# A change to a kernel

A Trainium2 kernel in Tile. Each change is traced through the code before it is run; then its result is given, and at the end why.

## The inputs

From the reference program:

~~~python
kernel_name = 'mk_gnn_preln_d4_gnn_r16_1c521f'
~~~

The reference program's inputs, by name, type and shape:

~~~text
x: float32 [3125, 256]
src: int32 [103125]
dst: int32 [103125]
edge_attr_18: float32 [103125, 18]
edge_attr_64: float32 [103125, 64]
edge_type_8: int32 [103125]
edge_weight: float32 [103125]
L0_gnn_Wqkv: float32 [256, 512]
L0_gnn_bqkv: float32 [512]
L0_gnn_Wk_rpe: float32 [18, 128]
L0_gnn_bk_rpe: float32 [128]
L0_gnn_Wq_rpe: float32 [18, 128]
L0_gnn_bq_rpe: float32 [128]
L1_gnn_Wq: float32 [256, 256]
L1_gnn_bq: float32 [256]
L1_gnn_Wk: float32 [256, 256]
L1_gnn_bk: float32 [256]
L1_gnn_Wv: float32 [256, 256]
L1_gnn_bv: float32 [256]
L1_gnn_We: float32 [64, 32]
L1_gnn_be: float32 [32]
L1_gnn_Wo: float32 [256, 256]
L1_gnn_bo: float32 [256]
L1_gnn_ln1_g: float32 [256]
L1_gnn_ln1_b: float32 [256]
L1_gnn_ln2_g: float32 [256]
L1_gnn_ln2_b: float32 [256]
L1_gnn_W1: float32 [256, 1024]
L1_gnn_b1: float32 [1024]
L1_gnn_W2: float32 [1024, 256]
L1_gnn_b2: float32 [256]
L1_gnn_alpha: float32 [1]
L1_gnn_beta: float32 [1]
L2_gnn_weight: float32 [8, 256, 256]
L2_gnn_gamma: float32 [256]
L2_gnn_beta: float32 [256]
L3_gnn_W: float32 [256, 256]
L3_gnn_attn_l: float32 [4, 64]
L3_gnn_attn_r: float32 [4, 64]
L3_gnn_bias: float32 [256]
~~~

## The kernel

This version passes the check below. Parts that the changes do not touch are left out, as marked.

~~~python
import numpy as np
import concourse.bacc as bacc
import concourse.bass as bass
import concourse.tile as tile
from concourse import mybir
from concourse.bass_utils import run_bass_kernel_spmd
F32 = mybir.dt.float32
F32R = mybir.dt.float32r
BF16 = mybir.dt.bfloat16
I32 = mybir.dt.int32
I16 = mybir.dt.int16
AF = mybir.ActivationFunctionType
OP = mybir.AluOpType
AX = mybir.AxisListType
PSUM = bass.MemoryType.PSUM
DRAM = bass.MemoryType.DRAM
N, E, D = 3125, 103125, 256
NB, B = 125, 25
CT = 34
CAP = 128 * CT
EP = E + CAP
HT = 806
BIG = 1.0e30
EW = 128 * 840
RW = 400
def run(steps):
    while True:
        try:
            next(steps)
        except StopIteration as e:
            return e.value
class Active:
    def __init__(self):
        self.steps = []
    def add(self, steps, first=False):
        self.steps.insert(0 if first else len(self.steps), steps)
    def advance(self):
        for a in list(self.steps):
            if next(a, 0) is not None:
                self.steps.remove(a)
class Gnn:
    def __init__(self, tc, I, O):
        self.tc, self.nc, self.I, self.O = tc, tc.nc, I, O
# ... lines 44 to 47 left out
    def rstd(self, pool, mv, P=NB, tag=""):
# ... lines 49 to 54 left out
        yield from self.pause(3)
# ... lines 56 to 58 left out
    def pause(self, n):
        for _ in range(n):
            yield
# ... lines 62 to 72 left out
    def transpose(self, pool, ps, x, name, gb=None, tag="tp"):
# ... lines 74 to 77 left out
        yield from self.pause(2)
# ... lines 79 to 101 left out
    def bcast_row(self, t, src):
        P, n = t.shape
        self.nc.sync.dma_start(t, bass.AP(tensor=src.tensor, offset=src.offset, ap=[[0, P], [1, n]]))
# ... lines 105 to 111 left out
    def run(self, upto=4):
        tc, nc = self.tc, self.nc
        with self.pool("const", 1) as self.c, self.pool("dram", 1, DRAM) as self.d:
            self.constants()
            self.memory()
            with (self.pool("pa", 1) as a, self.pool("pw", 2) as w, self.pool("tl", 3) as l,
                  self.pool("pps", 1, PSUM) as ps, self.pool("pp", 2, PSUM) as pp):
                self.prologue(a, w, ps)
                self.l0_tables(a, l, pp)
            flag = nc.values_load(self.flag[0:1, 0:1], min_val=0, max_val=1)
            with tc.If(flag > 0) as cmp:
                self.general()
            with cmp.Else():
                self.l0_edges()
                self.l0_attend()
                if upto > 1:
                    self.l1()
                if upto > 2:
                    self.l2()
                if upto > 3:
                    self.l3()
                else:
                    self.nc.sync.dma_start(self.O["out"], (self.X1, self.X2, self.X3)[upto - 1])
    def constants(self):
# ... lines 136 to 156 left out
        self.rp_dst = c.tile([1, B + 1], I32, name="rp_dst")
# ... lines 158 to 161 left out
    def memory(self):
        d = self.d
        self.T0kv = d.tile([N, 2, 384], F32, name="T0kv")
        self.T0q = d.tile([N, 3, 128], BF16, name="T0q")
        self.R = d.tile([EP, RW], F32, name="R")
        self.EAS = d.tile([2, 19, EW], F32, name="EAS")
# ... lines 168 to 193 left out
    def offset(self, row, b, eng=None):
        eng = eng or self.nc.sync
        if len(self.behind) > 1 and eng is self.nc.sync:
            with self.tc.issue_after(self.behind[-2].ins):
                return eng.value_load(row[0:1, b:b + 1], min_val=0, max_val=E)
        return eng.value_load(row[0:1, b:b + 1], min_val=0, max_val=E)
# ... lines 200 to 203 left out
    def prologue(self, a, w, ps):
        tc, nc, I = self.tc, self.nc, self.I
# ... lines 206 to 228 left out
        nc.vector.tensor_copy(self.rp_dst, pr)
# ... lines 230 to 232 left out
        for b in range(B):
            eng = nc.sync if b % 2 else nc.scalar
            win = bass.ds(self.offset(self.rp_dst, b, eng), CAP)
# ... lines 236 to 239 left out
        eas = [self.EAS[k].rearrange(flat).rearrange("(p c) -> p c", p=128) for k in range(2)]
        n = 19 * EW // 128 // 8
        for j in range(8):
# ... lines 243 to 246 left out
            for k in range(2):
                nc.gpsimd.dma_start(eas[k][:, j * n:(j + 1) * n], y[:, k].bitcast(F32))
# ... lines 249 to 291 left out
        for k, rp, bd in ((1, self.rp_dst, self.BD), (2, self.rp_src, self.BS)):
            cn = a.tile([1, B], F32, name="cn%d" % k)
            nc.vector.tensor_sub(cn, rp[:, 1:], rp[:, :B])
            nc.vector.tensor_scalar(cn, cn, CAP + 0.5, 0.0, op0=OP.is_gt, op1=OP.add,
# ... lines 296 to 321 left out
        for t in range(CT):
            nc.scalar.dma_start(self.R[E + t * 128:E + (t + 1) * 128], z)
# ... lines 324 to 348 left out
            q = a.tile([CT, B, 128], BF16, name=nm)
            for b0 in range(0, B, 4):
                n = min(4, B - b0)
                p = ps.tile([CT, 4, 128], F32, name="pr")
                for i in range(n):
                    nc.tensor.transpose(p[:, i], t[:, b0 + i], self.ident)
                nc.scalar.copy(q[:, b0:b0 + n], p[:, :n])
            nc.sync.dma_start(r.rearrange("b t p -> t b p"), q)
    def l0_tables(self, a, l, pp):
        nc, I = self.nc, self.I
        w0 = a.tile([128, 2, 512], F32, name="w0")
        self.load_w(w0, I["L0_gnn_Wqkv"])
        b0 = a.tile([1, 512], F32, name="b0")
        nc.sync.dma_start(b0, I["L0_gnn_bqkv"].rearrange("(o n) -> o n", o=1))
        for b in range(B):
            sl = slice(b * NB, (b + 1) * NB)
            x = l.tile([NB, D], F32, name="x")
            nc.sync.dma_start(x, I["x"][sl])
            h = l.tile([NB, D], F32, name="h")
            run(self.norm(l, x, h, AF.Relu))
            hT = run(self.transpose(l, pp, h, "hT"))
            p = pp.tile([NB, 512], F32, name="p")
            nc.tensor.matmul(p, lhsT=self.ones[0:1, :NB], rhs=b0, start=True, stop=False)
            for k in range(2):
                nc.tensor.matmul(p, lhsT=hT[:, k], rhs=w0[:, k], start=False, stop=k == 1)
            kv2 = l.tile([NB, 2, 384], F32R, name="kv2")
            self.split(kv2, p[:, 128:])
            q3 = l.tile([NB, 3, 128], BF16, name="q3")
            self.split3(l, q3, p[:, :128], 8.0 ** -0.5)
            nc.sync.dma_start(self.T0kv[sl], kv2.bitcast(F32))
            nc.scalar.dma_start(self.T0q[sl], q3)
    def rows_of(self, pool, rows, b, t0, t1, name, bufs=None):
        r = pool.tile([NB, (t1 - t0) * 128], BF16, name=name, bufs=bufs)
        self.nc.sync.dma_start(r, bass.AP(tensor=rows.tensor, offset=rows.offset + (b * CT + t0) * 128,
                                          ap=[[0, NB], [1, (t1 - t0) * 128]]))
        return r
    def onehot_edges(self, eng, o, ids, t0, t1):
        n = t1 - t0
        eng.tensor_tensor(
            o, ids[:, t0:t1, None].to_broadcast([128, n, NB]),
            self.iota_f[:, None, :NB].to_broadcast([128, n, NB]), op=OP.is_equal)
        return o
    def onehot_act(self, pool, neg, t0, t1, name):
        nc = self.nc
        o = pool.tile([128, t1 - t0, NB], F32, name=name)
        for t in range(t0, t1):
            nc.scalar.activation(o[:, t - t0], self.iota_f[:, :NB], AF.Abs, bias=neg[:, t:t + 1])
        nc.scalar.activation(o, o, AF.Relu, bias=self.ones[:, 0:1], scale=-1.0)
        return o
    def l0_edges(self):
        tc, nc, I = self.tc, self.nc, self.I
        G = CT // 2
        with (self.pool("e0", 1) as c, self.pool("ew", 2) as w, self.pool("er", 3) as w3,
              self.pool("erow", 9) as rw, self.pool("eps", 2, PSUM) as ps, self.pool("eps1", 1, PSUM) as ps1,
              tc.manual_schedule()):
            rpe = c.tile([19, 256], F32, name="rpe")
            nc.sync.dma_start(rpe, I["rpe"])
            rp2 = c.tile([128, 2, 256], F32R, name="rp2")
            zr = c.tile([128, 512], F32, name="zr")
            nc.vector.memset(zr, 0.0)
            nc.vector.tensor_copy(rp2.rearrange("p k n -> p (k n)"), zr)
            nc.vector.tensor_copy(rp2[0:19, 0], rpe)
            nc.vector.tensor_copy(rp2[32:51, 0], rpe)
            nc.vector.tensor_sub(rp2[0:19, 1], rpe, rp2[0:19, 0].bitcast(F32))
            nc.vector.tensor_sub(rp2[32:51, 1], rpe, rp2[0:19, 0].bitcast(F32))
            eas = [c.tile([128, CAP], F32R, name="eas%d" % i) for i in range(2)]
            for e in eas:
                nc.vector.tensor_copy(e.rearrange("p (a n) -> p a n", n=256),
                                      zr[:, None, :256].to_broadcast([128, 17, 256]))
            e64 = [c.tile([65, CAP], F32, name="e64%d" % i) for i in range(2)]
            We = c.tile([65, 32], F32, name="We")
            nc.sync.dma_start(We, I["We"])
            keep = c.tile([128, B, CT + 1], F32, name="keep")
            nc.vector.memset(keep, 1.0)
            nc.vector.memset(keep[:, :, 0], 0.0)
            mask = c.tile([128, 128], BF16, name="mask")
            nc.vector.tensor_scalar(mask, self.iota_f, self.iota_p, -2.0, op0=OP.is_le, op1=OP.mult)
            nit = c.tile([128, NB, CT], BF16, name="nit")
            nc.gpsimd.iota(nit, pattern=[[1, NB], [0, CT]], base=0, channel_multiplier=0,
                           allow_small_or_imprecise_dtypes=True)
# ... lines 429 to 451 stand in the diff
                    h = slice(i * CAP // 2, (i + 1) * CAP // 2)
                    nc.vector.tensor_scalar(ohl[:, h], ohl[:, h], self.iota_p[:NB], None, op0=OP.is_equal)
                    yield
                oh = w.tile([128, B, CT], BF16, name="oh")
                nc.vector.tensor_tensor(oh, hi[:, b, None].to_broadcast([128, B, CT]), nit[:, :B], op=OP.is_equal)
                yield
                m2 = m2s[b] = c.tile([128, 2, CT, B], F32, name="m2")
                active.add(earlier(b, oh))
                ol = c.tile([128, NB, CT], BF16, name="ol")
                for i in range(5):
                    h = slice(i * B, (i + 1) * B)
                    nc.vector.tensor_tensor(ol[:, h], lo[:, b, None].to_broadcast([128, B, CT]), nit[:, h],
                                            op=OP.is_equal)
                    yield
                Xn = c.tile([NB, B, CT + 1], F32, name="Xn")
                for g in range(2):
                    p = ps1.tile([128, 17, B], F32, name="sm", bufs=2)
                    for u in range(17):
                        t = g * 17 + u
                        nc.tensor.matmul(p[:NB, u], lhsT=ol[:, :, t], rhs=oh[:, :, t], start=True, stop=True)
                        if u % 6 == 5:
                            yield
                    yield from self.pause(2)
                    nc.scalar.copy(Xn[:, :, 1 + g * 17:18 + g * 17].rearrange("p h t -> p t h"), p[:NB])
                nc.vector.tensor_copy(Xn[:, :, 0], Xs[b - 1][:, :, CT] if b else self.S0)
                yield
                X = Xs[b] = w.tile([NB, B, CT + 1], F32, name="X")
                f = "p h t -> p (h t)"
                nc.vector.tensor_tensor_scan(X.rearrange(f), keep[:NB].rearrange(f), Xn.rearrange(f), 0.0,
                                             op0=OP.mult, op1=OP.add)
                yield from self.pause(2)
                Xp = w.tile([NB, 2, B, CT + 1], BF16, name="Xs")
                nc.scalar.copy(Xp[:, 0], X)
                yield from self.pause(2)
                nc.vector.tensor_sub(Xp[:, 1], X, Xp[:, 0])
                yield from self.pause(2)
                for g in range(2):
                    p = ps1.tile([128, 17, B], F32, name="sm", bufs=2)
                    for u in range(17):
                        t = g * 17 + u
                        o = ohl[:, t * 128:(t + 1) * 128]
                        for k in range(2):
                            nc.tensor.matmul(p[:, u], lhsT=o, rhs=Xp[:, k, :, t], start=k == 0, stop=k == 1)
                        if u % 3 == 2:
                            yield
                    yield from self.pause(1)
# ... lines 498 to 504 stand in the diff
                rk = w.tile([128, 2, CT], F32, name="rk")
                for k in range(2):
                    nc.vector.reduce_sum(rk[:, k], m2[:, k], axis=AX.X)
                    yield
                nc.vector.tensor_add(rk[:, 0], rk[:, 0], rk[:, 1])
                yield
                poss[b] = w.tile([128, CT], I32, name="pos")
                nc.vector.tensor_add(poss[b], rk[:, 0], bad[:, b])
            def earlier(b, oh):
                ohl, m2 = ohls[b], m2s[b]
                last = None
                for t0 in range(0, CT, 4):
                    n = min(4, CT - t0)
                    p = ps1.tile([128, 4, 128], F32, name="eq")
                    for i in range(n):
                        o = ohl[:, (t0 + i) * 128:(t0 + i + 1) * 128]
                        nc.tensor.matmul(p[:, i], lhsT=o, rhs=o, start=True, stop=False)
                        nc.tensor.matmul(p[:, i], lhsT=self.identb, rhs=mask, start=False, stop=True)
                    yield
                    yield
                    if last:
                        nc.vector.tensor_mul(*last)
                    m = w3.tile([128, 4, 128], BF16, name="m")
                    nc.scalar.activation(m[:, :n], p[:, :n], AF.Relu)
                    yield
                    yield
                    q = ps1.tile([128, 17, B], F32, name="sm", bufs=2)
                    for i in range(n):
                        nc.tensor.matmul(q[:, i], lhsT=m[:, i], rhs=oh[:, :, t0 + i], start=True, stop=True)
                    last = (m2[:, 0, t0:t0 + n], q[:, :n], oh[:, :, t0:t0 + n].rearrange("p h t -> p t h"))
                yield
                yield
# ... lines 537 to 543 stand in the diff
                    p = ps1.tile([128, 4, 32], F32, name="ep")
                    for i in range(n):
                        nc.tensor.matmul(p[:, i], lhsT=e64[b % 2][:, t0 + i::CT], rhs=We, start=True, stop=True)
                    yield from self.pause(3)
                    nc.scalar.copy(ep[:, t0:t0 + n], p[:, :n])
                    yield from self.pause(2)
                nc.sync.dma_start(self.EPD[b], ep)
            def onehot(k, part):
                b, g = divmod(k, G)
                if g % 4 == 0:
                    n = min(8, CT - 2 * g) * 128
                    if part == 0:
                        hot[k] = self.rows_of(w3, self.DLR, b, 2 * g, 2 * g + n // 128, "ohr", 4)
                    else:
                        oht = w3.tile([NB, n], F32R, name="oht")
                        nc.vector.tensor_scalar(oht, hot[k], self.iota_p[:NB], None, op0=OP.is_equal)
                        hot[k] = oht
            def project(k, u, part):
                b, g = divmod(k, G)
                if u == 0 and part == 0:
                    ps_[k] = ps.tile([128, 2, 512], F32, name="p")
                p, t = ps_[k], 2 * g + u
                if part == 0:
                    for h in range(2):
                        nc.tensor.matmul(p[:, u, 0:256], lhsT=eas[b % 2][:, t::CT], rhs=rp2[:, h], start=h == 0,
                                         stop=False, skip_group_check=True)
                else:
                    i = t % 8 * 128
                    for h in range(2):
                        nc.tensor.matmul(p[:, u, 128:512], lhsT=hot[k - g % 4][:, i:i + 128], rhs=kvs[b][:, h],
                                         start=False, stop=h == 1, skip_group_check=True)
            def row(k, part):
                if part == 0:
                    rows[k] = [rw.tile([128, 2, RW], F32, name="row")]
                    nc.scalar.copy(rows[k][0][:, :, 0:384], ps_[k][:, :, 128:512])
                elif part == 1:
                    rows[k].append(w.tile([128, 2, 128], F32, name="qk"))
                    nc.vector.tensor_mul(rows[k][1], ps_.pop(k)[:, :, 0:128], rows[k][0][:, :, 0:128])
                else:
                    nc.vector.reduce_sum(rows[k][0][:, :, 384:400],
                                         rows[k][1].rearrange("p t (h d) -> p t h d", h=16), axis=AX.X)
            def scatter(k, u):
                b, g = divmod(k, G)
                t = 2 * g + u
                i = nc.gpsimd.indirect_dma_start(
                    out=self.R, out_offset=bass.IndirectOffsetOnAxis(ap=poss[b][:, t:t + 1], axis=0),
                    in_=rows[k][0][:, u], in_offset=None, bounds_check=E - 1, oob_is_err=False)
# ... lines 591 to 605 stand in the diff
                    if i == 0:
                        if 0 <= k + 9 < K:
                            onehot(k + 9, 0)
                    if i == 1 and 0 <= k + 4 < K:
                        onehot(k + 4, 1)
                    if 0 <= k + 2 < K:
                        for j in range(i * 4 // 3, (i + 1) * 4 // 3):
                            project(k + 2, j // 2, j % 2)
                    if 0 <= k + 1 - (i == 0) < K:
                        row(k + 1 - (i == 0), (i + 2) % 3)
                    if 0 <= k and i < 2:
                        scatter(k, i)
                    active.advance()
                k += 1
    def seg_masks(self, w, ps, ids, H):
        nc = self.nc
        d = w.tile([128, CT + 1], F32, name="d")
        nc.vector.memset(d[:, 0:CT + 1:CT], -BIG)
        dt = w.tile([128, CT - 1], F32, name="dt")
        nc.vector.tensor_tensor(dt, ids[:, 1:], ids[:, :-1], op=OP.not_equal)
        yield
        nc.vector.tensor_scalar_mul(d[:, 1:CT], dt, -BIG)
        yield
        nf = w.tile([128, H, CT], F32, name="nf")
        nc.scalar.copy(nf, d[:, None, 0:CT].to_broadcast([128, H, CT]))
        nb = w.tile([128, H, CT], F32, name="nb")
        nc.scalar.copy(nb, d[:, None, 1:CT + 1].to_broadcast([128, H, CT]))
        p = ps.tile([H, 2, 128], F32, name="sp")
        nc.tensor.transpose(p[:, 0], ids[:, 0:1].to_broadcast([128, H]), self.ident)
        nc.tensor.transpose(p[:, 1], ids[:, CT - 1:CT].to_broadcast([128, H]), self.ident)
        yield from self.pause(3)
        si = w.tile([H, 128, 2], F32, name="si")
        nc.scalar.copy(si, p.rearrange("h k p -> h p k"))
        si = si.rearrange("h p k -> h (p k)")
        yield from self.pause(3)
        e = w.tile([H, 257], F32, name="e")
        nc.vector.memset(e[:, 0:257:256], -BIG)
        et = w.tile([H, 255], F32, name="et")
        nc.vector.tensor_tensor(et, si[:, 1:], si[:, :-1], op=OP.not_equal)
        yield
        nc.vector.tensor_scalar_mul(e[:, 1:256], et, -BIG)
        return nf, nb, e
    def seg_shift(self, w, ps, sc, masks, H):
        nc = self.nc
        nf, nb, e = masks
        def scan(name, neg, x, back, shape):
            o = w.tile(shape, F32, name=name)
            f = "p a b -> p (a b)"
            of, nf_, xf = ((t.rearrange(f) if len(t.shape) == 3 else t) for t in (o, neg, x))
            if back:
                of, nf_, xf = of[:, ::-1], nf_[:, ::-1], xf[:, ::-1]
            nc.vector.tensor_tensor_scan(of, nf_, xf, -BIG, op0=OP.add, op1=OP.max)
            return o
        s3 = [128, H, CT]
        F = scan("F", nf, sc, False, s3)
        yield
        G = scan("G", nb, F, True, s3)
        yield
        p = ps.tile([H, 2, 128], F32, name="sp")
        nc.tensor.transpose(p[:, 0], G[:, :, 0], self.ident)
        nc.tensor.transpose(p[:, 1], G[:, :, CT - 1], self.ident)
        yield from self.pause(3)
        q = w.tile([H, 128, 2], F32, name="q2")
        nc.scalar.copy(q, p.rearrange("h k p -> h p k"))
        yield from self.pause(3)
        F2 = scan("F2", e[:, 0:256], q, False, [H, 256])
        yield
        G2 = scan("G2", e[:, 1:257], F2, True, [H, 256])
        yield
        g2 = G2.rearrange("h (p k) -> h k p", k=2)
        r = ps.tile([128, 2, H], F32, name="sp")
        for k in range(2):
            nc.tensor.transpose(r[:, k], g2[:, k], self.ident[:H, :H])
        yield from self.pause(3)
        nc.scalar.copy(G[:, :, 0:CT:CT - 1], r.rearrange("p k h -> p h k"))
        yield
        F = scan("F", nf, G, False, s3)
        yield
        G = scan("G", nb, F, True, s3)
        yield
        nc.vector.tensor_sub(sc, sc, G)
    def l0_attend(self):
        tc, nc, I = self.tc, self.nc, self.I
# ... lines 689 to 691 left out
        with (self.pool("a1", 1) as a1, self.pool("aw", 2) as w, self.pool("ao", 4) as ohp,
# ... lines 693 to 699 left out
            blocks, ks, vs, hot, qs, ms, masks, active = {}, {}, {}, {}, {}, {}, {}, Active()
            def load(k):
                b, g = divmod(k, G)
                if g == 0:
                    v = nc.sync.value_load(self.rp_src[0:1, b:b + 1], min_val=0, max_val=E)
                    q = w.tile([NB, 3, 128], BF16, name="q", bufs=3)
                    nc.sync.dma_start(q, self.T0q[b * NB:(b + 1) * NB])
                    blocks[b] = [self.R[bass.ds(v, CAP)].rearrange("(p t) c -> p t c", p=128), q]
                win = blocks[b][0][:, GS[g][0]:GS[g][1]]
                n = GS[g][1] - GS[g][0]
                ks[k] = kp.tile([128, n, 128], F32, name="k")
                nc.sync.dma_start(ks[k], win[:, :, 0:128])
                vs[k] = vp.tile([128, n, 272], F32, name="v")
                nc.sync.dma_start(vs[k], win[:, :, 128:RW])
            def onehot(k, part):
                b, g = divmod(k, G)
                t0, t1 = GS[g]
                if part == 0:
                    far = w.tile([NB, t1 - t0, 128], F32, name="far")
                    nc.scalar.activation(far, ic[:, t0:t1], AF.Abs, bias=nmid[:, b:b + 1])
                    hot[k] = far
                else:
                    oht = w.tile([NB, t1 - t0, 128], BF16, name="oht", bufs=3)
                    nc.vector.tensor_scalar(oht, hot[k], self.half[:, b:b + 1], None, op0=OP.is_le)
                    hot[k] = oht
            def expand(k, u):
# ... lines 726 to 731 left out
                if u < t1 - t0:
                    q, pi = blocks[b][1:3]
                    nc.tensor.matmul(pi[:, t0 + u:t0 + u + 1], lhsT=hot[k][:, u], rhs=self.next[:NB],
                                     start=True, stop=True)
                    for h in range(3):
                        nc.tensor.matmul(qs[k][:, u], lhsT=hot[k][:, u], rhs=q[:, h], start=h == 0, stop=h == 2)
            def score(k, part):
# ... lines 739 to 744 left out
                elif part == 1:
# ... lines 746 to 753 left out
            def before(b):
                yield
                pi = blocks[b][2]
                ids = w.tile([128, CT], F32, name="ids", bufs=3)
                nc.vector.tensor_scalar_add(ids, pi, -1.0)
# ... lines 759 to 761 left out
                m = yield from self.seg_masks(sg, ps, ids, 16)
                masks[b] = m, ids, neg
            def rest(b):
                sc = blocks.pop(b)[-1]
                m, ids, neg = masks.pop(b)
# ... lines 767 to 771 left out
                def early(g, u):
# ... lines 773 to 777 left out
                    if g in OTHER:
                        if u == 2:
                            self.onehot_edges(nc.vector, ohs[g], ids, t0, t1)
# ... lines 781 to 789 left out
                def add(g, u):
                    t = GS[g][0] + u
                    if t == 0:
                        agg.append(ps.tile([NB, 272], F32, name="agg"))
                    if t < GS[g][1]:
                        nc.tensor.matmul(agg[0], lhsT=ohs[g][:, u], rhs=vs[b * G + g][:, u], start=t == 0,
                                         stop=t == CT - 1)
# ... lines 797 to 807 left out
                active.add(self.l0_finish(f, ps, agg[0], slice(b * NB, (b + 1) * NB), x))
            k = -6
            while k < K or active.steps:
                if k == 0:
                    self.l1_weights(a1)
                if 0 <= k + 5 < K:
                    load(k + 5)
                for i in range(5):
# ... lines 816 to 825 left out
                    if i == 4:
                        if (k + 2) % G == G - 1 and 0 <= k + 2 < K:
                            active.add(before((k + 2) // G))
                        if 0 < k <= K:
                            score(k - 1, 2)
                            if k % G == 0:
                                active.add(rest(k // G - 1), True)
                    active.advance()
                for d in (hot, vs):
                    d.pop(k + 2 if d is hot else k - 19, None)
                k += 1
    def l1_weights(self, pool):
        nc, I = self.nc, self.I
# ... lines 839 to 844 left out
    def l0_finish(self, w, ps, agg, sl, x=None):
        nc, I = self.nc, self.I
# ... lines 847 to 868 left out
        yield from self.pause(2)
        gT = yield from self.transpose(w, ps, g, "gT", self.ln1)
        yield from self.pause(2)
        p = ps.tile([NB, 512], F32, name="fp")
        yield from self.project(p, gT, self.w1, 256, 768)
        yield from self.pause(3)
        kv = w.tile([NB, 2, 264], F32, name="kv")
        nc.gpsimd.memset(kv[:, 0, 256:264], 0.0)
        nc.vector.tensor_add(kv[:, :, 0:256], p.rearrange("p (k n) -> p k n", k=2),
                             self.b1[:, 256:].rearrange("p (k n) -> p k n", k=2))
        yield
        nc.sync.dma_start(self.T1kv[sl], kv.rearrange("p k n -> p (k n)")[:, 0:520])
        p = ps.tile([NB, 512], F32, name="fp")
        yield from self.project(p[:, :256], gT, self.w1, 0, 256)
        yield from self.pause(2)
# ... lines 884 to 890 left out
        yield from self.pause(2)
        nc.vector.tensor_sub(q2[:, 1], y, q2[:, 0].bitcast(F32))
        nc.sync.dma_start(self.T1q[sl], q2.bitcast(F32))
    def l1(self):
        tc, nc, I = self.tc, self.nc, self.I
# ... lines 896 to 899 left out
        with (self.pool("b1", 1) as a1, self.pool("bw", 2) as w, self.pool("bo", 5) as ohp,
# ... lines 901 to 905 left out
            blocks, hot, qs = {}, {}, {}
            def slot(k):
                return 2 * k % M, L - 2 - 2 * k // M % (L - 1)
            def load(b):
                ew = w.tile([128, CT], F32, name="ew", bufs=3)
                nc.sync.dma_start(ew, self.ewD[:, b])
                ids = w.tile([128, CT], F32, name="ids", bufs=3)
                nc.sync.dma_start(ids, self.dlD[:, b])
                q = w.tile([NB, 2, D], F32R, name="q")
                nc.sync.dma_start(q.bitcast(F32), self.T1q[b * NB:(b + 1) * NB])
                ep = w.tile([128, CT, 32], F32, name="ep")
                nc.sync.dma_start(ep, self.EPD[b])
                neg = w.tile([128, CT], F32, name="neg")
                sc = w.tile([128, 8, CT], F32, name="sc")
                blocks[b] = ew, ids, q, ep, neg, sc
            def gather(k, u):
                m0, l0 = slot(k)
                b, g = divmod(k, G)
                nc.gpsimd.indirect_dma_start(
                    out=flat[:, m0 + u, l0 * 264:l0 * 264 + 520], out_offset=None, in_=self.T1kv,
                    in_offset=bass.IndirectOffsetOnAxis(ap=src[:, b, 2 * g + u:2 * g + u + 1], axis=0))
            def onehot(k):
                hot[k // 2] = self.rows_of(w, self.DLR, 0, 2 * k, min(2 * k + 4, B * CT), "ohr")
            def expand(k):
                b, g = divmod(k, G)
                if k % 2 == 0:
                    r = hot.pop(k // 2)
                    oht = w.tile(list(r.shape), F32R, name="oht")
                    nc.vector.tensor_scalar(oht, r, self.iota_p[:NB], None, op0=OP.is_equal)
                    hot["now"] = oht
                p = pq.tile([128, 2, D], F32, name="p")
                q = blocks[b][2]
                for u in range(2):
                    i = (k % 2 * 2 + u) * 128
                    for h in range(2):
                        nc.tensor.matmul(p[:, u], lhsT=hot["now"][:, i:i + 128], rhs=q[:, h], start=h == 0, stop=h == 1)
                qs[k] = p
            def score(k, part):
# ... lines 944 to 951 left out
                elif part == 1:
# ... lines 953 to 955 left out
            def before(b):
                ids, neg = blocks[b][1], blocks[b][4]
                nc.vector.tensor_scalar_mul(neg, ids, -1.0)
                masks[b] = yield from self.seg_masks(sg, ps, ids, 8)
            def rest(b):
                ew, ids, _, _, neg, sc = blocks.pop(b)
# ... lines 962 to 977 left out
                def add(g):
                    v, oh = vs.pop(g), ohs.pop(g)
                    for u in range(2):
                        nc.tensor.matmul(agg, lhsT=oh[:, u], rhs=v[:, u], start=g + u == 0, stop=g == G - 1 and u == 1)
# ... lines 982 to 991 left out
                active.add(finish(agg, b))
            def finish(agg, b):
                sl = slice(b * NB, (b + 1) * NB)
                yield from self.pause(2)
                x = yield from self.l1_finish(f, ps, agg, sl, min(WAIT, 1 + 8 * (B - 1 - b)))
                active.add(self.l2_table(f, ps, sl, x))
            K = B * G
            masks, active = {}, Active()
            k = -6
            while k < K or active.steps:
                if k == 0:
                    self.l1_finish_weights(a1)
                if k == -6:
                    load(0)
                elif (k + 10) % G == 0 and 0 < (k + 10) // G < B:
                    load((k + 10) // G)
                if 0 <= k + 6 < K and k % 2 == 0:
                    onehot(k + 6)
                for u in range(2):
# ... lines 1011 to 1016 left out
                    active.advance()
                if 0 <= k - 1 < K:
                    score(k - 1, 2)
                    if k % G == 0:
                        active.add(rest(k // G - 1), True)
                    elif k % G == G - 10:
                        active.add(before(k // G))
                active.advance()
                k += 1
    def l1_finish_weights(self, pool):
        nc, I = self.nc, self.I
# ... lines 1028 to 1046 left out
    def l1_finish(self, w, ps, agg, sl, wait=1):
# ... lines 1048 to 1057 left out
        yield from self.pause(wait)
# ... lines 1059 to 1066 left out
        yield from self.pause(4)
# ... lines 1068 to 1098 left out
        yield from self.pause(3)
# ... lines 1100 to 1107 left out
    def l2_table(self, w, ps, sl, x):
# ... lines 1109 to 1111 left out
        yield from self.pause(2)
# ... lines 1113 to 1115 left out
        for j in range(4):
# ... lines 1117 to 1120 left out
            yield from self.pause(2)
# ... lines 1122 to 1124 left out
    def l2(self):
        tc, nc, I = self.tc, self.nc, self.I
        with (self.pool("c1", 1) as a1, self.pool("cg", 24) as gp, self.pool("coh", 3) as ohp,
# ... lines 1128 to 1130 left out
            for b in range(B):
                sl = slice(b * NB, (b + 1) * NB)
                agg = ps.tile([NB, D], F32, name="agg")
                for t in range(CT):
# ... lines 1135 to 1138 left out
                    nc.gpsimd.indirect_dma_start(
                        out=r, out_offset=None, in_=self.T2,
                        in_offset=bass.IndirectOffsetOnAxis(ap=ix[:, b, t:t + 1], axis=0))
# ... lines 1142 to 1146 left out
    def l2_finish(self, a1, w, ps, pq):
        nc, I = self.nc, self.I
# ... lines 1149 to 1163 left out
        for k in range(2):
            mv = w.tile([128, 2], F32, name="mv2")
            nc.vector.bn_aggr(mv, st[:, k].rearrange("p b s -> p (b s)"))
            rs, nm = run(self.rstd(w, mv, 128))
# ... lines 1168 to 1178 left out
        for b in range(B):
# ... lines 1180 to 1188 left out
            run(self.norm(w, x, h, AF.Relu))
            hT = run(self.transpose(w, ps, h, "hT"))
            p = ps.tile([NB, D], F32, name="agg")
            run(self.project(p, hT, wf, 0, D))
# ... lines 1193 to 1206 left out
    def l3(self):
        tc, nc, I = self.tc, self.nc, self.I
        with (self.pool("d1", 1) as a1, self.pool("dg", 3) as gp, self.pool("do", 4) as ohp,
# ... lines 1210 to 1213 left out
            for b in range(B):
# ... lines 1215 to 1219 left out
                ids = dl[:, b]
                f = gp.tile([128, CT, 260], F32, name="f")
                p = ps.tile([128, CT, 4], F32, name="p")
                for t in range(CT):
                    nc.gpsimd.indirect_dma_start(
                        out=f[:, t], out_offset=None, in_=self.T3,
                        in_offset=bass.IndirectOffsetOnAxis(ap=src[:, b, t:t + 1], axis=0))
# ... lines 1227 to 1233 left out
                run(self.seg_shift(w, ps, sc, run(self.seg_masks(w, ps, ids, 4)), 4))
                nc.scalar.activation(f[:, :, D:260], sc.rearrange("p h t -> p t h"), AF.Exp)
                agg = ps.tile([NB, 260], F32, name="agg")
                for t0 in range(0, CT, 2):
                    oh = ohp.tile([128, 2, NB], F32, name="oh")
                    self.onehot_edges(nc.vector, oh, ids, t0, t0 + 2)
# ... lines 1240 to 1244 left out
                run(self.l3_finish(w, ps, agg, sl))
# ... lines 1246 to 1260 left out
    def general(self):
        tc, nc, I = self.tc, self.nc, self.I
# ... lines 1263 to 1271 left out
        for H, dv, bounds, tile_, finish, weights in (
# ... lines 1273 to 1276 left out
            with (self.pool("g1", 1) as c, self.pool("gw", 1) as w, self.pool("gf", 1) as f,
# ... lines 1278 to 1282 left out
                with tc.For_i(0, B, 1) as b:
                    sl = bass.ds(b * NB, NB)
# ... lines 1285 to 1307 left out
                    if finish:
                        run(finish(f, ps, acc, sl))
# ... lines 1310 to 1327 left out
    def g_bounds(self, c, bounds, b):
        nc = self.nc
        t = c.tile([1, 2], I32, name="bd")
        nc.sync.dma_start(t, bounds[bass.ds(b, 1)])
        return tuple(nc.values_load(t[0:1, k:k + 1], min_val=0, max_val=HT) for k in range(2))
    def g_base(self, w, b):
        t = w.tile([128, 1], F32, name="base")
        self.nc.sync.dma_start(t, self.BASE[bass.ds(b, 1)].rearrange("o p -> p o"))
        return t
    def g_ints(self, w, k, j, name):
        t = w.tile([128, 1], I32, name=name)
        self.nc.sync.dma_start(t, self.I["meta"][bass.ds(j * 128, 128), k:k + 1])
        return t
    def g_ids(self, w, b, j):
        di = self.g_ints(w, 1, j, "di")
        ids = w.tile([128, 1], F32, name="ids")
        self.nc.vector.tensor_sub(ids, di, self.g_base(w, b))
        return ids
# ... lines 1346 to 1351 left out
    def g_onehot(self, w, ps, ids):
        oh = w.tile([128, NB], F32, name="oh")
        self.nc.vector.tensor_scalar(oh, self.iota_f[:, :NB], ids, None, op0=OP.is_equal)
        return oh, self.g_transpose(w, ps, oh, NB, F32, "oht")
    def g_expand(self, w, ps, oht, table, b, n, parts, dt, name):
# ... lines 1357 to 1360 left out
        nc.sync.dma_start(x.bitcast(F32) if dt == F32R else x, table[bass.ds(b * NB, NB)])
# ... lines 1362 to 1365 left out
    def g_l0_edges(self, w, ps, b, j, S):
        nc = self.nc
        ids = self.g_ids(w, b, j)
        bad = w.tile([128, 1], F32, name="bad")
        nc.vector.tensor_scalar(bad, ids, 0.0, None, op0=OP.is_lt)
        nc.vector.scalar_tensor_tensor(bad, ids, NB - 0.5, bad, op0=OP.is_gt, op1=OP.add)
# ... lines 1372 to 1402 left out
        nc.sync.dma_start(ea, self.I["ea18"][:, bass.ds(j * 128, 128)])
# ... lines 1404 to 1407 left out
        oh, oht = self.g_onehot(w, ps, ids)
        kv = self.g_expand(w, ps, oht, self.T0kv, b, 384, 2, F32R, "kv")
        qp = w.tile([128, 128], F32, name="qp")
        nc.vector.tensor_copy(qp, row[:, 0:128])
        nc.vector.tensor_add(row[:, 0:128], row[:, 128:256], kv[:, 0:128])
        nc.vector.tensor_copy(row[:, 128:384], kv[:, 128:384])
        nc.vector.tensor_mul(qp, qp, row[:, 0:128])
        nc.vector.reduce_sum(row[:, 384:400], qp.rearrange("p (h d) -> p h d", h=16), axis=AX.X)
        nc.gpsimd.indirect_dma_start(
            out=self.R, out_offset=bass.IndirectOffsetOnAxis(ap=pos[:, 0:1], axis=0),
            in_=row, in_offset=None, bounds_check=E - 1, oob_is_err=False)
    def g_l0_tile(self, w, ps, b, j):
        nc = self.nc
        r = w.tile([128, RW], F32, name="r")
        nc.sync.dma_start(r, self.R[bass.ds(j * 128, 128)])
        sp = w.tile([NB, 2], F32, name="sp")
        nc.sync.dma_start(sp, self.SPAN[bass.ds(b, 1)].rearrange("o p k -> (o p) k"))
        fi = w.tile([NB, 1], F32, name="fi")
        nc.sync.dma_start(fi, self.FIRST[bass.ds(j, 1)].to_broadcast([NB, 1]))
# ... lines 1427 to 1442 left out
    def g_gather(self, w, table, ix, n, width):
        t = w.tile([128, width], F32, name="gat")
        self.nc.gpsimd.indirect_dma_start(out=t[:, 0:n], out_offset=None, in_=table,
                                          in_offset=bass.IndirectOffsetOnAxis(ap=ix, axis=0))
        return t
    def g_l1_tile(self, w, ps, b, j):
        nc = self.nc
        ids = self.g_ids(w, b, j)
        kv = self.g_gather(w, self.T1kv, self.g_ints(w, 0, j, "si"), 520, 528)
        ea = w.tile([65, 128], F32, name="ea")
        nc.sync.dma_start(ea, self.I["ea64"][:, bass.ds(j * 128, 128)])
        ew = w.tile([128, 1], F32, name="ew")
        nc.sync.dma_start(ew, self.I["ew"][bass.ds(j * 128, 128)].rearrange("(p o) -> p o", o=1))
        ep = ps.tile([128, 32], F32, name="a")
        nc.tensor.matmul(ep, lhsT=ea, rhs=self.We, start=True, stop=True)
        oh, oht = self.g_onehot(w, ps, ids)
        q = self.g_expand(w, ps, oht, self.T1q, b, D, 2, F32R, "q")
        k3 = kv[:, 0:D].rearrange("p (h d) -> p h d", h=8)
        nc.vector.tensor_add(k3, k3, ep[:, None].to_broadcast([128, 8, 32]))
        nc.vector.tensor_mul(kv[:, 0:D], kv[:, 0:D], q)
# ... lines 1463 to 1465 left out
        return sc, kv[:, 264:528], oh, oht
# ... lines 1467 to 1469 left out
    def g_l2_tile(self, w, ps, b, j):
        nc = self.nc
        ids = self.g_ids(w, b, j)
# ... lines 1473 to 1475 left out
        return self.g_gather(w, self.T2, ix, D, D), self.g_onehot(w, ps, ids)[0]
    def g_l3_tile(self, w, ps, b, j):
        nc = self.nc
        ids = self.g_ids(w, b, j)
        f = self.g_gather(w, self.T3, self.g_ints(w, 0, j, "si"), 260, 260)
        oh, oht = self.g_onehot(w, ps, ids)
# ... lines 1482 to 1500 left out
def host(inputs):
    a = {k: np.asarray(v) for k, v in inputs.items()}
    def edges(x, fill):
        return np.concatenate([x, np.full((CAP,) + x.shape[1:], fill, x.dtype)])
    def cols(x):
        x = np.concatenate([x.T, np.ones((1, E), x.dtype)])
        return np.ascontiguousarray(np.concatenate([x, np.zeros((x.shape[0], EW - E), x.dtype)], 1))
    r = {"x": a["x"],
# ... lines 1509 to 1511 left out
         "ea18": cols(a["edge_attr_18"]), "ea64": cols(a["edge_attr_64"]),
# ... lines 1513 to 1521 left out
def kernel(**inputs):
    arrays = host(inputs)
    nc = bacc.Bacc("TRN2", target_bir_lowering=False, num_devices=1)
    I = {k: nc.dram_tensor(k, v.shape, mybir.dt.from_np(v.dtype), kind="ExternalInput").ap()
         for k, v in arrays.items()}
    O = {"out": nc.dram_tensor("out", (N, D), F32, kind="ExternalOutput").ap()}
    with tile.TileContext(nc) as tc:
        Gnn(tc, I, O).run()
    return run_bass_kernel_spmd(nc, [arrays], core_ids=[0]).results[0]["out"]
~~~

## The check

Each version is built for the chip and then run in the instruction-level simulator with its race detector on. The run must end, and the outputs must be finite and agree with the reference within bounds. A version can fail by a data race, a semaphore race, a deadlock, NaN or inf, wrong values, a read of memory that it has not written, or a refusal by the build. The simulator fills memory that was never written with NaN and refuses most reads of bytes that still belong to an earlier tile. Tile gives a tile its slot at its first write; tiles of one tag take their slots in the order in which the code first writes them, while other ready work may be reordered; a deadlock over slots is found when the kernel is built. The race detector takes semaphore waits and drains, with what follows from them, as order. Queue order serves between TensorE's matmuls and transposes, except in the row-tile case below; on another engine it does not order a compute instruction's write after an earlier compute instruction's read, whatever the distance. It also counts as data races, when nothing orders them, two engines on one PSUM bank and 32-partition quadrant, reads included; two matmuls from different row tiles of one tiling mode into one bank and quadrant; and two Pool instructions in which different Q7 cores both read or both write the same 16 partitions, the cores being counted from each operand's start partition. A wait on an engine's compute instruction covers its earlier compute instructions. Most reads of SBUF or PSUM bytes last written under another tensor's name are refused, padding included.

## Change 1, to the kernel above

~~~diff
--- before.py
+++ after.py
@@ -429,23 +429,26 @@
             lo = self.keep(c, self.loD, BF16, "lo")
             hi = self.keep(c, self.hiD, BF16, "hi")
             bad = self.keep(c, self.badD, F32, "bad")
-            kvs, ohls, poss, Xs, hot, ps_, rows, m2s, wins, active = {}, {}, {}, {}, {}, {}, {}, {}, {}, Active()
+            kvs, ohls, poss, Xs, hot, ps_, rows, m2s, active = {}, {}, {}, {}, {}, {}, {}, {}, Active()
             done = set()
-            def load(b, what):
-                if b >= B:
-                    return
-                if b not in wins:
-                    wins[b] = bass.ds(nc.sync.value_load(self.rp_dst[0:1, b:b + 1], min_val=0, max_val=E), CAP)
-                if what == "ids":
+            def load_ids(b):
+                if b < B:
                     ohls[b] = self.rows_of(c, self.LOR, b, 0, CT, "ohl")
-                elif what == "features":
-                    for k in range(2):
-                        nc.sync.dma_start(eas[b % 2][32 * k:32 * k + 19].bitcast(F32), self.EAS[k][:, wins[b]])
-                elif what == "nodes":
-                    kvs[b] = w.tile([NB, 2, 384], F32R, name="kv")
-                    nc.sync.dma_start(kvs[b].bitcast(F32), self.T0kv[b * NB:(b + 1) * NB])
-                else:
-                    nc.sync.dma_start(e64[b % 2], I["ea64"][:, wins[b]])
+            def loads(b):
+                kvs[b] = w.tile([NB, 2, 384], F32R, name="kv")
+                nc.sync.dma_start(kvs[b].bitcast(F32), self.T0kv[b * NB:(b + 1) * NB])
+                v = nc.sync.value_load(self.rp_dst[0:1, b:b + 1], min_val=0, max_val=E)
+                for k in range(2):
+                    nc.sync.dma_start(eas[b % 2][32 * k:32 * k + 19].bitcast(F32), self.EAS[k][:, bass.ds(v, CAP)])
+                    yield from self.pause(4)
+                if b + 1 < B:
+                    yield from more(b + 1)
+            def more(b):
+                v = nc.sync.value_load(self.rp_dst[0:1, b:b + 1], min_val=0, max_val=E)
+                n = CAP // 4
+                for k in range(4):
+                    nc.sync.dma_start(e64[b % 2][:, k * n:(k + 1) * n], I["ea64"][:, bass.ds(v + k * n, n)])
+                    yield from self.pause(5)
             def places(b):
                 ohl = ohls[b]
                 for i in range(2):
@@ -498,7 +501,7 @@
                     nc.vector.tensor_mul(m2[:, 1, g * 17:(g + 1) * 17], p,
                                          oh[:, :, g * 17:(g + 1) * 17].rearrange("p h t -> p t h"))
                     if g:
-                        load(b + 1, "ids")
+                        load_ids(b + 1)
                     yield
                 while b not in done:
                     yield
@@ -537,7 +540,6 @@
                 nc.vector.tensor_mul(*last)
                 done.add(b)
             def features(b):
-                load(b + 1, "more")
                 ep = w.tile([128, CT, 32], F32, name="ep")
                 for t0 in range(0, CT, 4):
                     n = min(4, CT - t0)
@@ -591,15 +593,14 @@
                 if k or u:
                     tc.declare_no_dep(i.ins, group="scatter", reason="the rows are distinct")
                 tc.add_to_no_dep_group("scatter", i.ins)
-            for what in ("ids", "more"):
-                load(0, what)
+            load_ids(0)
+            run(more(0))
             K = B * G
             k = -G
             while k < K:
                 if k % G == 0 and k // G + 1 < B:
                     b = k // G + 1
-                    load(b, "nodes")
-                    load(b, "features")
+                    active.add(loads(b))
                     active.add(places(b))
                     active.add(features(b))
                 for i in range(3):
~~~

### Trace

1. Hunks in order.
   - Hunk 1: `wins` and `load(b, what)` go. In come `load_ids(b)` (tag `ohl`, pool `c`), generator `loads(b)` (tag `kv`, `eas[b % 2]`, registers from `rp_dst`) and generator `more(b)` (`e64[b % 2]` in four column quarters from `ea64`).
   - Hunk 2: `load(b + 1, "ids")` becomes `load_ids(b + 1)` in `places`.
   - Hunk 3: `load(b + 1, "more")` leaves the start of `features(b)`.
   - Hunk 4: the prologue becomes `load_ids(0)` and `run(more(0))`. In the loop, two immediate loads become `active.add(loads(b))`, ahead of `places` and `features`.
   - No PSUM tile, semaphore or compute instruction changes.

2. Names. With the hunks filled in, `l0_edges` is fully printed. Do any uses of `wins` or `load(` survive? All four call sites are replaced, and `wins` was used only inside `load`. `run` in `run(more(0))` is the module-level function, which steps a generator until `StopIteration`; the method is `self.run`. `loads` names `more`, which is defined before any generator is stepped. No undefined name remains.

3. Stepping. `advance` removes a generator when `next(a, 0)` is not None. A bare `yield` gives None and exhaustion gives 0, so `loads` lives until it ends. The loop calls `active.advance()` three times per `k`, and a block has G = 17 values of `k`, so a frame has 51 advances, numbered 0 to 50. In `loads(b)`: advance 0 gives the `kv` DMA, the register load and EAS part 0; advance 4 gives EAS part 1; advance 8 enters `more(b + 1)` with quarter 0; quarters 1, 2 and 3 come at 13, 18 and 23; it ends at 28. All loads are traced inside one frame.

4. Does `e64` have its data before its reader? `features(b)` reads `e64[b % 2][:, t0 + i::CT]`, which spans all 4352 columns, from advance 0 of frame b. Frame 0 (k = -17): `run(more(0))` has traced all four quarters of `e64[0]`; n = 1088 and 4·1088 = 4352, so no column is left out. Frame 1 (k = 0): `e64[1]` was filled by `loads(0)` at advances 8 to 23 of frame 0. Frame 12: `e64[0]` was filled in frame 11. Last, frame 24 (B = 25): `e64[0]` was filled by `loads(23)`; `loads(24)` fails `b + 1 < B` and fetches nothing more. Each read follows its four writes in traced order, so the tracked dependencies point the right way.

5. Does a write of `e64` overtake an older reader? In frame b, `more(b + 1)` writes `e64[(b + 1) % 2]`, the buffer of `features(b - 1)`. That generator makes nine trips (34 tiles in fours) of 3 + 2 yields, so 45 yields. Its last matmul is traced at advance 40 and its `EPD` store at 45. It ends in frame b - 1, before advance 8 of frame b. The DMA therefore has a write-after-read dependency on finished-in-trace matmuls, and Tile generates that wait. Within frame b itself, `features(b)` reads the other parity. Closed.

6. `eas`. `loads(b)` writes rows 0–18 and 32–50 of `eas[b % 2]` at advances 0 and 4 of the frame starting at k = (b-1)·17. The previous user is block b - 2, whose last tile is projected by `project(k + 2, ...)` at k = (b-1)·17 - 3, earlier in the trace. The first reader of block b is `project` at k = 17b - 2, that is, 15 values of `k` after the frame began. For b = 1: writes at k = 0 and 1, the read at k = 15. For b = 0: writes at k = -17 and -16, the read at k = -2. The remaining rows keep the zeros set at the start. The later second DMA, at advance 4, is still well ahead.

7. `kv`, two slots. `kvs[b]` is first written at advance 0 of frame b, so the slot of `kvs[b - 2]` is needed. Its last matmul is traced at k = 17(b-1) - 3, before that write, so no later-traced reader can hold the slot. The lookup `kvs[b]` first happens at k = 17b - 2, after `loads(b)` has filled the dictionary. The move from the top of the trip to the first advance crosses only `project` calls of block b - 1. Closed.

8. `ohl`, a single slot in `c`. `load_ids(b + 1)` stands exactly where the old call stood. From the printed yields, `places(b)` adds `earlier` at advance 3 and reaches this load 33 yields later, at 36. `earlier(b)` is first stepped at 4 and traces its ninth group at 4 + 32 = 36, behind `places` in the list. So the new tile's first write is traced just before the last reads of the old one. Could the sync queue then form a cycle? The DMA waits for those matmuls. TensorE's work up to there needs `kv`, `eas`, `e64` and `ohr` data, and in the new order the first three were all issued by advance 23, before the waiting DMA; `hot` rows are fetched several `k` ahead of use. The wait therefore depends on nothing queued behind it on sync. The change takes no load from before this point and puts it after, so no cycle appears.

9. Sync queue in general. Could an early quarter DMA that waits on TensorE block a load TensorE needs? Quarter 0 waits for `features(b - 1)`, whose work was traced before frame b. Those matmuls need only older DMAs. The same holds for EAS and `kv`. Every new wait points backwards in the trace.

10. Addresses. `bass.ds(v + k * n, n)` has v at most E = 103125, so the largest end is 103125 + 3264 + 1088 = 107477, below EW = 107520. Row count: `cols` adds a row of ones to 64, giving 65, equal to the `e64` partitions. Shapes on both sides are [65, 1088]. Arithmetic on runtime values inside `bass.ds` already occurs in `bass.ds(j * 128, 128)`, and a held value is a proper value from `value_load`, not a raw register. Two register loads per block replace one, but each is used over 4 or 15 advances instead of nearly a whole frame, so register demand at any moment does not rise.

11. DMA rules. Each quarter is 65 runs of 4352 bytes, both last dims contiguous, far below the 65,535 descriptors per engine in the Trainium skill's DMA page. That page warns that DMAs through one engine are unordered without a semaphore. The four quarters write disjoint columns, and the two EAS parts disjoint partitions, so they need no mutual order. A matmul reading strided columns needs all four completions; Tile's access tracking covers each overlap.

12. SBUF growth: none, since no tile is added or widened. Values: the bytes landed in `ohl`, `kv`, `eas` and `e64` equal those of the single-DMA form, column for column.

13. Weighing. No fault was found. The riskiest new access is the quartered write of `e64[(b + 1) % 2]` from advance 8, against `features(b - 1)` and `features(b + 1)`. It is closed by `for t0 in range(0, CT, 4)` with five yields a trip, which ends at advance 45 of 51, and by the last quarter at advance 23. The remaining doubt is the builder's handling of `v + k * n` and of the extra waits. The forecast is that the version passes.

Verdict before the run: it passes the check (chance of passing: 92 in 100).

### Result

The version passed the check.

## Why change 1 passed

A near version read memory that it had not written, or went out of bounds:

~~~text
RuntimeError: Attempt to read data for sbuf tensor e640_4925 (id: 1032) accessed memory that's potentially conflicting with
  - bt_1485 (line 309, 
~~~

From that version to this one:

~~~diff
--- before.py
+++ after.py
@@ -442,6 +442,4 @@
                     nc.sync.dma_start(eas[b % 2][32 * k:32 * k + 19].bitcast(F32), self.EAS[k][:, bass.ds(v, CAP)])
                     yield from self.pause(4)
-                if b == 0:
-                    yield from more(0)
                 if b + 1 < B:
                     yield from more(b + 1)
@@ -597,4 +595,5 @@
                 tc.add_to_no_dep_group("scatter", i.ins)
             load_ids(0)
+            run(more(0))
             K = B * G
             k = -G
~~~

The easiest place to break is the first fill of `e64[0]`. `features(0)` is stepped from advance 0 of its frame, and its first matmul reads `e64[b % 2][:, t0 + i::CT]`, a column stride that reaches into all four quarters. `loads(b)` fetches `e64` only for the next block, by `more(b + 1)`, so nothing inside the loop fills `e64[0]` for block 0. `run(more(0))`, before the loop, does: four slices of 1088 columns, 4352 in all.

The near version lacked that line and ran `more(0)` inside `loads(0)`, after two pauses of 4. Its quarters would come at advances 8, 13, 18 and 23, after `features(0)` had begun reading. Its message names `e640_4925`, the name pattern `"e64%d" % i` with i = 0, against the earlier tile `bt_1485`. The message as printed does not name the reading access, but that matmul is the only reader of `e64` in the printed `l0_edges`. The rule comes from the check: most reads of bytes that still belong to an earlier tile are refused, and this matmul's is one of them.

Later blocks hold too: `more(b + 1)` finishes its four DMAs at advance 23 of frame b, and the last matmul of `features(b - 1)` came at advance 40 of the frame before.

The trace in hindsight. The forecast was right. Step 4 decided it: `run(more(0))` precedes the read at advance 0, the very order the near version broke, and its recount of 4·1088 holds. Step 5 covers the buffer's reuse, and the counts 45 and 23 recount correctly.

Step 2 is false in a count: "All four call sites are replaced". The old code calls `load(` at five: `"ids"` in `places`, `"more"` in `features`, the `for what` loop, `"nodes"` and `"features"`. All five are replaced, so the conclusion stands. Step 7 is too narrow where it says that the move "crosses only `project` calls": between the top of the trip and the first advance stand also, for `0 <= k`, `onehot(k + 9, 0)`, which issues nothing there since g is 9, `row(k, 2)` and `scatter(k, 0)`. None of them touches `kv` or `eas`, so its conclusion stands too.

The doubts left in step 13, on `v + k * n` and the extra waits, are settled for the build and the simulator; a chip is not run. No step rested on left-out lines for its deciding point.

To carry over. When loads move from a reader's start into a staggered generator that prefetches for the next block, check separately who fills the first block's buffer, and compare the advance of each part's write with the reader's first advance.
